# A change to a kernel

A Trainium2 kernel in raw Bass. Each change is traced through the code before it is run; then its result is given, and at the end why.

## The inputs

From the reference program:

~~~python
kernel_name = 'mk_conv_preact_d4_conv_nchw128_r4_c3ca42'
~~~

The reference program's inputs, by name, type and shape:

~~~text
x: float32 [4, 32, 16, 16]
L0_conv_w1: float32 [8, 32]
L0_conv_b1: float32 [8]
L0_conv_bn_gamma: float32 [8]
L0_conv_bn_beta: float32 [8]
L0_conv_bn_mean: float32 [8]
L0_conv_bn_var: float32 [8]
L0_conv_w2: float32 [49, 8]
L0_conv_b2: float32 [49]
L1_conv_conv1_w: float32 [32, 32, 3, 3]
L1_conv_conv1_b: float32 [32]
L1_conv_bn1_g: float32 [32]
L1_conv_bn1_b: float32 [32]
L1_conv_bn1_m: float32 [32]
L1_conv_bn1_v: float32 [32]
L1_conv_off_w: float32 [18, 32, 3, 3]
L1_conv_off_b: float32 [18]
L1_conv_dconv_w: float32 [32, 32, 3, 3]
L1_conv_dconv_b: float32 [32]
L1_conv_bn2_g: float32 [32]
L1_conv_bn2_b: float32 [32]
L1_conv_bn2_m: float32 [32]
L1_conv_bn2_v: float32 [32]
L2_conv_w_d: float32 [5, 32, 32, 1, 9]
L2_conv_w_u: float32 [5, 32, 32, 1, 9]
L2_conv_w_r: float32 [5, 32, 32, 9, 1]
L2_conv_w_l: float32 [5, 32, 32, 9, 1]
L3_conv_gn_weight: float32 [32]
L3_conv_gn_bias: float32 [32]
L3_conv_w1: float32 [64, 32]
L3_conv_b1: float32 [64]
L3_conv_w2: float32 [32, 64]
L3_conv_b2: float32 [32]
~~~

## The kernel

This version passes the check below. Parts that the changes do not touch are left out, as marked.

~~~python
from contextlib import ExitStack
import concourse.bass as bass
from concourse import mybir
F32 = mybir.dt.float32
BF16 = mybir.dt.bfloat16
ALU = mybir.AluOpType
ACT = mybir.ActivationFunctionType
AX = mybir.AxisListType
B, C, H, W = 4, 32, 16, 16
P = B * C
HW = H * W
Q = 32
RANK = 8
K7 = 7
FILTERS = RANK + 1
HALO7 = 8 + K7 - 1
ROWS7 = 11
UNITS7 = 5
HID_BANKS = (1, 2, 0, 1)
TAPS = 9
PAD = H + 2
OFFS = 2 * TAPS * B
NB = 3
STEPS = 20
LANE = 4 * H
DOTS = 4
ROUND = 12582912.0
KNN = 9
LINE = 96
LINES = 3
G = LINES * B
SPAN = LINE * LINES
VAR, GAMMA, BIAS, MEAN, BETA = (NB * i for i in range(5))
W1R = 5 * NB
GN_W, GN_B, FFN_B2, FFN_B1, EPS, OFF_B = (W1R + RANK * B + i for i in range(6))
NPAR = OFF_B + OFFS
C_AVG, C_PAIR, C_NORM, C_DOTS = 0, P, 2 * P, 2 * P + B
C_BASE = C_DOTS + DOTS * DOTS * B
C_IOTA = C_BASE + 2 * OFFS
NCST = C_IOTA + 16
PARTS3 = 3 * KNN * B
CB_EYE, CB_NEG, CB_COUNT, CB_TAP, CB_ONE = 0, LINE, 2 * LINE, 2 * LINE + KNN * B, 2 * LINE + KNN * (B + G)
NCB = CB_ONE + LINE
W_CONV, W_OFF, W_DEF = 0, TAPS * P, TAPS * P + TAPS * OFFS
NW1 = W_DEF + TAPS * P
WARM = (9, 16, 12, 14, 10, 4)
SPREAD3 = ((3, 0), (7, 8), (4, 2), (5, 4), (6, 6))
DOTS_FIRST = 2
MIX_FIRST = 6
HAT_GROUPS = ((0, 1), (1, 3), (3, 6), (6, 9))
POOL_UNITS = {(0, 1), (1, 1), (5, 1), (7, 1)}
ABS_AT = (1, 3)
VECTOR_DRAINS = {19, 27, 33, 35}
def pieces(step):
    r = H // 2 ** (5 - step % 5)
    if step // 5 % 2:
        r = (H - r) % H
    return [(r, 0, H - r)] + ([(0, H - r, r)] if r else [])
def updates(steps):
    return sum(len(pieces(n)) for n in range(steps))
def build(nc, x_d, par_d, ident_d, taps_d, wa_d, wb_d, wc_d, cst_d, sel_d, sel0_d, cb_d, out_d):
    with ExitStack() as ctx:
        def sb(name, shape, dt=F32):
            return ctx.enter_context(nc.sbuf_tensor(name, shape, dt))
        def sem(name):
            return ctx.enter_context(nc.semaphore(name))
        def view(ap, *dims):
            return bass.AP(ap.tensor, ap.offset, [list(ap.ap[0])] + [list(d) for d in dims])
        ps = ctx.enter_context(nc.psum_tensor("ps", [P, 8, 512], F32))
        par = sb("par", [P, NPAR])
        ident = sb("ident", [P, P])
        cst = sb("cst", [P, NCST])
        sel = sb("sel", [PARTS3, KNN * P], BF16)
        cb = sb("cb", [P, NCB], BF16)
        taps7 = sb("taps7", [P, FILTERS, HALO7, W])
        sel0 = sb("sel0", [3 * Q, RANK * P], BF16)
        zeros = sb("zeros", [P, 512], BF16)
        wa = sb("wa", [P, NW1])
        wband = sb("wband", [P, STEPS, 12, C])
        wc = sb("wc", [P, 4 * P])
        bnstd = sb("bnstd", [P, NB])
        bnscale = sb("bnscale", [P, NB])
        bnrec = sb("bnrec", [P, NB])
        bnshift = sb("bnshift", [P, NB])
        bnt = sb("bnt", [P, NB])
        x0 = sb("x0", [P, HW])
        x1 = sb("x1", [P, HW])
        x2 = sb("x2", [P, HW])
        x3 = sb("x3", [P, HW])
        st6 = sb("st6", [P, 5, 6])
        mv = sb("mv", [P, 5, 2])
        std = sb("std", [P, 5])
        rstd = sb("rstd", [P, 5])
        g0 = sb("g0", [P, HW])
        g0t = sb("g0t", [P, 2, P])
        f0 = sb("f0", [Q, HW])
        fr0 = sb("fr0", [Q, 2, HW])
        fparts = sb("fparts", [3 * Q, HW], BF16)
        hid = sb("hid", [P, RANK, HW])
        prod3 = sb("prod3", [P, 2 * UNITS7, HW])
        prod0 = prod3[:, :, :].rearrange("p (u r) n -> p u r n", r=2)
        part0 = sb("part0", [P, 8, HW])
        g1p = sb("g1p", [P, PAD, PAD])
        a1x = sb("a1x", [P, 3, PAD * W])
        base = sb("base", [P, 2, OFFS])
        base0 = sb("base0", [P, 2, 2 * B, 16])
        pos = sb("pos", [P, 2, OFFS])
        hats = sb("hats", [P, 2, TAPS, 2 * B, 16])
        mixed = sb("mixed", [P, 2, TAPS * P])
        st = sb("st", [P, 2, 2, B, HW])
        s = sb("s", [P, 2, 2, B, HW])
        r1 = sb("r1", [P, HW])
# ... lines 113 to 124 left out
        kn = sb("kn", [P, SPAN], BF16)
# ... lines 126 to 146 left out
        x_loaded, par_loaded, ident_loaded = sem("x_loaded"), sem("par_loaded"), sem("ident_loaded")
        taps_loaded, late_taps_loaded, sel0_loaded = sem("taps_loaded"), sem("late_taps_loaded"), sem("sel0_loaded")
        wa_loaded, band_zeroed, band_loaded = sem("wa_loaded"), sem("band_zeroed"), sem("band_loaded")
        cst_loaded, wc_loaded, stored = sem("cst_loaded"), sem("wc_loaded"), sem("stored")
        v_step, a_step, g_step = sem("v_step"), sem("a_step"), sem("g_step")
        bn_std, zeros_ready = sem("bn_std"), sem("zeros_ready")
        bn_ready, borders_zeroed = sem("bn_ready"), sem("borders_zeroed")
        var_ready, std_ready = sem("var_ready"), sem("std_ready")
        g0_ready, g0_turned, g0t_ready = sem("g0_ready"), sem("g0_turned"), sem("g0t_ready")
        f_done, f_ready, fparts_ready = sem("f_done"), sem("f_ready"), sem("fparts_ready")
        hid_done, hid_ready, filt_done = sem("hid_done"), sem("hid_ready"), sem("filt_done")
        prod0_ready, fold0_ready, sum0_ready = sem("prod0_ready"), sem("fold0_ready"), sem("sum0_ready")
        g1_ready, conv_done, a1_ready = sem("g1_ready"), sem("conv_done"), sem("a1_ready")
        a1_left, a1_right, off_done = sem("a1_left"), sem("a1_right"), sem("off_done")
        base_ready = sem("base_ready")
        mixed_done, mixed_ready = sem("mixed_done"), sem("mixed_ready")
        pos_ready, own_dist_ready, dist_ready = sem("pos_ready"), sem("own_dist_ready"), sem("dist_ready")
        absd_ready, hats_ready = sem("absd_ready"), sem("hats_ready")
        prod_v, prod_g = sem("prod_v"), sem("prod_g")
        turned, drained_a, drained_v = sem("turned"), sem("drained_a"), sem("drained_v")
        sampled, r1_ready, x2_ready = sem("sampled"), sem("r1_ready"), sem("x2_ready")
        g2_ready = sem("g2_ready")
# ... lines 169 to 179 left out
        kn_ready, above_ready, rank_done = sem("kn_ready"), sem("above_ready"), sem("rank_done")
# ... lines 181 to 188 left out
        def group_of(k):
            return next(c for c, (k0, k1) in enumerate(HAT_GROUPS) if k0 <= k < k1)
        def hat_group(c):
            k0, k1 = HAT_GROUPS[c]
            return view(hats[:, 0, k0, 0, 0:1], (TAPS * 8 * 16, 2), (16, 8 * (k1 - k0)), (1, 16))
        def distances(c):
            k0, k1 = HAT_GROUPS[c]
            return (view(pos[:, 0, 8 * k0:8 * k0 + 1], (OFFS, 2), (1, 8 * (k1 - k0)), (0, 16)),
                    view(cst[:, C_IOTA:C_IOTA + 1], (0, 2), (0, 8 * (k1 - k0)), (1, 16)))
        def flat_group(c):
            k0, k1 = HAT_GROUPS[c]
            return view(hats[:, 0, k0, 0, 0:1], (TAPS * 8 * 16, 2), (1, 128 * (k1 - k0)))
        def inner(padded):
            return padded[:, 1:1 + H, 1:1 + W]
        def rows(flat):
            return flat.rearrange("p (h w) -> p h w", w=W)
        g3v = g3p[:, :].rearrange("p (h w) -> p h w", w=PAD)
        def to_columns(b, j):
            return (view(g2[Q * b:Q * b + Q, j:j + 1], (4, 4), (W, H)),
                    view(yt[Q * j:Q * j + Q, b, 0:1], (H, 4), (1, H)))
        def to_rows(pair, j, i):
            return (view(yt[Q * j:Q * j + Q, 2 * pair, i:i + 1], (LANE, 2), (H, 4), (4, 4)),
                    view(ytb[Q * i:Q * i + Q, 2 * pair, j:j + 1], (LANE, 2), (4, 4), (W, 4)))
        def to_image(b, i):
            return (view(ytb[Q * i:Q * i + Q, b, 0:1], (W, 4), (1, W)),
                    view(t3[Q * b:Q * b + Q, W * i:W * i + 1], (4 * W, 4), (1, W)))
        def moves(pair, engine):
            share = {"vector": (0, 4), "scalar": (4, 7), "gpsimd": (7, 8)}[engine]
            return [(2 * pair + n // 4, n % 4) for n in range(*share)]
        def turns(pair, engine):
            share = {"vector": (0, 9), "scalar": (9, 14), "gpsimd": (14, 16)}[engine]
            return [(pair, n // 4, n % 4) for n in range(*share)]
        block = ctx.enter_context(nc.Block())
        @block.sync
        def _(sp):
            sp.dma_start(x0[:, :], x_d).then_inc(x_loaded, 16)
            sp.dma_start(par[:, :], par_d).then_inc(par_loaded, 16)
            sp.dma_start(ident[:, :], ident_d).then_inc(ident_loaded, 16)
            sp.dma_start(taps7[:, 0:4, :, :], taps_d[:, 0:4, :, :]).then_inc(taps_loaded, 16)
            sp.dma_start(sel0[:, :], sel0_d).then_inc(sel0_loaded, 16)
            sp.dma_start(taps7[:, 4:FILTERS, :, :], taps_d[:, 4:FILTERS, :, :]).then_inc(late_taps_loaded, 16)
            sp.dma_start(cst[:, :], cst_d).then_inc(cst_loaded, 16)
            sp.dma_start(wa[:, 0:W_DEF], wa_d[:, 0:W_DEF]).then_inc(wa_loaded, 16)
            sp.dma_start(wa[:, W_DEF:NW1], wa_d[:, W_DEF:NW1]).then_inc(wa_loaded, 16)
            sp.wait_ge(band_zeroed, 1)
            for a in range(4):
                sp.dma_start(wband[Q * a:Q * a + Q, :, a:a + TAPS, :], wb_d).then_inc(band_loaded, 16)
            sp.dma_start(wc[:, :], wc_d).then_inc(wc_loaded, 16)
            sp.dma_start(sel[:, :], sel_d).then_inc(wc_loaded, 16)
            sp.dma_start(cb[:, :], cb_d).then_inc(wc_loaded, 16)
            sp.wait_ge(y_ready, 1)
            sp.dma_start(out_d, y[:, :]).then_inc(stored, 16)
            sp.wait_ge(stored, 16)
        @block.gpsimd
        def _(g):
            own = [0]
            def step(ins):
                own[0] += 1
                ins.then_inc(g_step, 1)
                g.wait_ge(g_step, own[0])
            for a in range(4):
                part = slice(Q * a, Q * a + Q)
                if a > 0:
                    g.memset(wband[part, :, 0:a, :], 0.0).then_inc(g_step, 1)
                    own[0] += 1
                if a < 3:
                    g.memset(wband[part, :, a + TAPS:12, :], 0.0).then_inc(g_step, 1)
                    own[0] += 1
            g.wait_ge(g_step, own[0])
            g.memset(g1p[:, :, :], 0.0).then_inc(band_zeroed, 1)
            g.memset(a1x[:, :, :], 0.0).then_inc(g_step, 1)
            g.memset(avp[:, :, :], 0.0).then_inc(g_step, 1)
            own[0] += 2
            g.wait_ge(g_step, own[0])
            g.memset(kn[:, :], 1.0).then_inc(g_step, 1)
            g.memset(norms0[:, :], 0.0).then_inc(g_step, 1)
            own[0] += 2
            g.wait_ge(g_step, own[0])
            g.memset(dots0[:, :], 0.0).then_inc(borders_zeroed, 1)
            g.wait_ge(prod0_ready, 1)
            step(g.tensor_tensor(part0[:, 1, :], part0[:, 0, :], prod0[:, 0, 0, :], ALU.add))
            g.wait_ge(prod0_ready, 2)
            step(g.tensor_tensor(part0[:, 2, :], part0[:, 1, :], prod0[:, 1, 0, :], ALU.add))
            step(g.tensor_tensor(part0[:, 3, :], part0[:, 2, :], prod0[:, 1, 1, :], ALU.add))
            g.wait_ge(fold0_ready, 1)
            g.tensor_tensor(part0[:, 5, :], part0[:, 3, :], part0[:, 4, :], ALU.add).then_inc(sum0_ready, 1)
            g.wait_ge(cst_loaded, 16)
            g.wait_ge(par_loaded, 16)
            step(g.tensor_tensor(base[:, :, :], cst[:, C_BASE:C_BASE + 2 * OFFS].rearrange("p (a b) -> p a b", a=2),
                                 view(par[:, OFF_B:OFF_B + 1], (0, 2), (1, OFFS)), ALU.add))
            g.tensor_tensor(base0[:, :, :, :], view(base[:, 0, 0:1], (OFFS, 2), (1, 2 * B), (0, 16)),
                            view(cst[:, C_IOTA:C_IOTA + 1], (0, 2), (0, 2 * B), (1, 16)),
                            ALU.subtract).then_inc(base_ready, 1)
            g.wait_ge(pos_ready, 1)
            def distance(c):
                dist, grid = distances(c)
                g.tensor_tensor(hat_group(c), dist, grid, ALU.subtract).then_inc(dist_ready, 1)
            def multiply(k, half):
                g.wait_ge(hats_ready, group_of(k) + 1)
                if k >= 2:
                    g.wait_ge(turned, 4 * (k - 1))
                g.tensor_tensor(
                    st[:, k % 2, half, :, :].rearrange("p b (y x) -> p b y x", x=W),
                    view(hats[:, half, k, 0, 0:1], (16, B), (1, H), (0, W)),
                    view(hats[:, half, k, B, 0:1], (16, B), (0, H), (1, W)), ALU.mult).then_inc(prod_g, 1)
            distance(1)
            units = sorted(POOL_UNITS)
# ... lines 296 to 301 left out
            for pair in range(2):
                for b, j in moves(pair, "gpsimd"):
                    src, dst = to_columns(b, j)
                    g.tensor_copy(dst, src).then_inc(y_laid[pair], 1)
            for pair in range(2):
                g.wait_ge(pair_updated[pair], updates(STEPS // 2))
                for turn in turns(pair, "gpsimd"):
                    src, dst = to_rows(*turn)
                    g.tensor_copy(dst, src).then_inc(y_laid[pair], 1)
            for pair in range(2):
                g.wait_ge(pair_updated[pair], updates(STEPS))
                for b, i in moves(pair, "gpsimd"):
                    src, dst = to_image(b, i)
                    g.tensor_copy(dst, src).then_inc(t_laid, 1)
            g.wait_ge(g3_ready, 1)
            g.wait_ge(g3p_ready, 3)
            g.tensor_tensor(maps[:, 4, 0:305], g3p[:, 0:305], g3p[:, 19:324], ALU.mult).then_inc(map_g, 1)
            g.wait_ge(av_ready, 1)
            g.tensor_tensor(rows(lap[:, 1, :]), avp[:, 1:1 + H, 0:W], avp[:, 1:1 + H, 2:2 + W],
                            ALU.add).then_inc(lap_ready, 1)
            g.wait_ge(gn_ready, 1)
            g.tensor_scalar(rows(gnout[:, :]), g3v[:, 1:1 + H, 1:1 + W], gn[:, 3:4], par[:, GN_B:GN_B + 1],
                            ALU.mult, ALU.add).then_inc(gnout_ready, 1)
            g.wait_ge(df_ready, 1)
            step(g.tensor_scalar(df[:, 1, :], df[:, 0, :], 7.0, ROUND, ALU.mult, ALU.add))
            g.tensor_scalar(view(kn[:, 0:1], (PAD, H), (1, W)), rows(df[:, 1, :]), ROUND - 1.0, float(KNN),
                            ALU.subtract, ALU.min).then_inc(kn_ready, 1)
            g.wait_ge(gnout_ready, 1)
            g.wait_ge(p3_ready, 2)
# ... lines 331 to 334 left out
        def _(a):
            def norm_std(n):
                a.wait_ge(var_ready, n + 1)
                a.activation(std[:, n:n + 1], mv[:, n, 1:2], ACT.Sqrt,
                             bias=par[:, EPS:EPS + 1]).then_inc(std_ready, 1)
            a.wait_ge(par_loaded, 16)
            a.activation(bnstd[:, :], par[:, VAR:VAR + NB], ACT.Sqrt,
                         bias=par[:, EPS:EPS + 1]).then_inc(bn_std, 1)
            norm_std(0)
            a.wait_ge(bn_ready, 1)
            a.wait_ge(f_done, 1)
            a.activation(f0[:, :], ps[0:Q, 0, 0:HW], ACT.Relu, bias=bnshift[0:Q, 0:1],
                         scale=bnscale[0:Q, 0:1]).then_inc(f_ready, 1)
            a.activation(fparts[0:Q, :], ps[0:Q, 0, 0:HW], ACT.Relu, bias=bnshift[0:Q, 0:1],
                         scale=bnscale[0:Q, 0:1]).then_inc(f_ready, 1)
            for i in range(4):
                a.wait_ge(hid_done, i + 1)
                a.activation(hid[:, 2 * i:2 * i + 2, :].rearrange("p r n -> p (r n)"), ps[:, HID_BANKS[i], :],
                             ACT.Copy).then_inc(hid_ready, 1)
            norm_std(1)
            a.wait_ge(borders_zeroed, 1)
            a.wait_ge(conv_done, 1)
            a.activation(a1x[:, 1, W:W + HW], ps[:, 0, 0:HW], ACT.Relu, bias=bnshift[:, 1:2],
                         scale=bnscale[:, 1:2]).then_inc(a1_ready, 1)
            a.wait_ge(a1_ready, 1)
            a.activation(rows(a1x[:, 2, W:W + HW])[:, :, 0:W - 1], rows(a1x[:, 1, W:W + HW])[:, :, 1:W],
                         ACT.Copy).then_inc(a1_left, 1)
            def mixed_out(n):
                a.wait_ge(mixed_done, n + 1)
                a.activation(mixed[:, n // 3, 384 * (n % 3):384 * (n % 3) + 384], ps[:, 1 + n, 0:384],
                             ACT.Copy).then_inc(mixed_ready, 1)
            def hat(c):
                a.wait_ge(absd_ready, c + 1)
                a.activation(flat_group(c), flat_group(c), ACT.Relu, bias=1.0).then_inc(hats_ready, 1)
            mixed_out(0)
            hat(0)
# ... lines 371 to 375 left out
            for e in range(4 * TAPS):
# ... lines 377 to 386 left out
                a.activation(s[:, k % 2, kb, 2 * pair:2 * pair + 2, :], ps[:, 1 + e % 6, :],
                             ACT.Copy).then_inc(drained_a, 1)
            a.wait_ge(sampled, 2 * TAPS)
            a.activation(r1[:, :], ps[:, 0, 0:HW], ACT.Relu, bias=bnshift[:, 2:3],
                         scale=bnscale[:, 2:3]).then_inc(r1_ready, 1)
            norm_std(2)
            a.wait_ge(g2_ready, 1)
            for pair in range(2):
                for b, j in moves(pair, "scalar"):
                    src, dst = to_columns(b, j)
                    a.activation(dst, src, ACT.Copy).then_inc(y_laid[pair], 1)
            for pair in range(2):
                a.wait_ge(pair_updated[pair], updates(STEPS // 2))
                for turn in turns(pair, "scalar"):
                    src, dst = to_rows(*turn)
                    a.activation(dst, src, ACT.Copy).then_inc(y_laid[pair], 1)
            for pair in range(2):
                a.wait_ge(pair_updated[pair], updates(STEPS))
                for b, i in moves(pair, "scalar"):
                    src, dst = to_image(b, i)
                    a.activation(dst, src, ACT.Copy).then_inc(t_laid, 1)
            norm_std(3)
            a.wait_ge(g3_ready, 1)
            a.wait_ge(g3p_ready, 3)
            a.activation(maps[:, 0, :], g3p[:, :], ACT.Square).then_inc(sq_ready, 1)
            a.wait_ge(avg_done, 1)
            a.activation(inner(avp), rows(ps[:, 0, 0:HW]), ACT.Copy).then_inc(av_ready, 1)
            a.wait_ge(norms_done, 1)
            a.activation(norms0[:, 0:PAD * PAD], ps[0:B, 7, 0:PAD * PAD], ACT.Copy).then_inc(norms0_ready, 1)
            a.wait_ge(gn_paired, 1)
            a.activation(gn[:, 1:2], ps[:, 5, 0:1], ACT.Sqrt, bias=par[:, EPS:EPS + 1]).then_inc(gn_std, 1)
            a.wait_ge(norms_turned, 1)
            a.activation(nn[:, :, :].rearrange("p k g -> p (k g)"), ps[0:LINE, 0, 0:KNN * G],
                         ACT.Sqrt).then_inc(nn_ready, 1)
            a.wait_ge(dots_done, 1)
            a.activation(dots0[:, 0:PAD * PAD], ps[0:DOTS * B, 1, 0:PAD * PAD], ACT.Copy).then_inc(dots0_ready, 1)
            a.wait_ge(sim_ready, 3)
            a.activation(ex[:, :, :], sim[:, :, :], ACT.Exp).then_inc(ex_ready, 1)
# ... lines 425 to 427 left out
            a.activation(hff[:, 0, :], ps[:, 0, 0:HW], ACT.Relu,
                         bias=par[:, FFN_B1:FFN_B1 + 1]).then_inc(h_a, 1)
        @block.vector
        def _(v):
            own = [0]
            def step(ins):
                own[0] += 1
                ins.then_inc(v_step, 1)
                v.wait_ge(v_step, own[0])
            def stats(n, image):
                step(v.bn_stats(st6[:, n, :], image))
                v.bn_aggr(mv[:, n, :], st6[:, n, :]).then_inc(var_ready, 1)
            def rstd_of(n):
                v.wait_ge(std_ready, n + 1)
                step(v.reciprocal(rstd[:, n:n + 1], std[:, n:n + 1]))
            def normed(n, out, image, signal):
                v.wait_ge(var_ready, n + 1)
                rstd_of(n)
                v.tensor_scalar(out, image, mv[:, n, 0:1], rstd[:, n:n + 1], ALU.subtract,
                                ALU.mult).then_inc(signal, 1)
            v.memset(zeros[:, :], 0.0).then_inc(zeros_ready, 1)
            v.wait_ge(x_loaded, 16)
            stats(0, x0[:, :])
# ... lines 451 to 464 left out
            v.tensor_tensor(fparts[2 * Q:3 * Q, :], fr0[:, 0, :], fr0[:, 1, :],
                            ALU.subtract).then_inc(fparts_ready, 1)
            v.wait_ge(filt_done, 1)
            step(v.tensor_tensor(part0[:, 0, :], ps[:, 3, 0:HW], x0[:, :], ALU.add))
            v.wait_ge(hid_ready, 1)
            v.tensor_tensor(prod0[:, 0, 0, :], ps[:, 3, HW:2 * HW], hid[:, 0, :], ALU.mult).then_inc(prod0_ready, 1)
            for i in range(1, UNITS7):
                n = 2 if i < UNITS7 - 1 else 1
                v.wait_ge(filt_done, i + 1)
                v.wait_ge(hid_ready, min(i + 1, 4))
                v.tensor_tensor(prod0[:, i, 0:n, :], ps[:, 3 + i, 0:n * HW].rearrange("p (a b) -> p a b", a=n),
                                hid[:, 2 * i - 1:2 * i - 1 + n, :], ALU.mult).then_inc(prod0_ready, 1)
                if i == 2:
                    v.wait_ge(prod0_ready, 3)
                    v.tensor_tensor(part0[:, 4, :], prod0[:, 2, 0, :], prod0[:, 2, 1, :],
                                    ALU.add).then_inc(fold0_ready, 1)
            v.wait_ge(prod0_ready, UNITS7 - 1)
            step(v.tensor_tensor(part0[:, 6, :], prod0[:, 3, 0, :], prod0[:, 3, 1, :], ALU.add))
            v.wait_ge(prod0_ready, UNITS7)
            step(v.tensor_tensor(part0[:, 7, :], part0[:, 6, :], prod0[:, 4, 0, :], ALU.add))
            v.wait_ge(sum0_ready, 1)
            step(v.tensor_tensor(x1[:, :], part0[:, 7, :], part0[:, 5, :], ALU.add))
            stats(1, x1[:, :])
            v.wait_ge(borders_zeroed, 1)
            normed(1, inner(g1p), rows(x1[:, :]), g1_ready)
            v.wait_ge(band_loaded, 64)
            for n in range(0, STEPS, 5):
                v.tensor_scalar(wband[:, n:n + 5, :, :], wband[:, n:n + 5, :, :], 2.0, None,
                                ALU.mult).then_inc(band_doubled, 1)
                if n == 0:
                    v.wait_ge(a1_ready, 1)
                    v.tensor_copy(rows(a1x[:, 0, W:W + HW])[:, :, 1:W],
                                  rows(a1x[:, 1, W:W + HW])[:, :, 0:W - 1]).then_inc(a1_right, 1)
            v.wait_ge(off_done, 1)
            v.wait_ge(base_ready, 1)
# ... lines 500 to 503 left out
            def minus_abs(c):
                if c in (0, 2):
                    v.wait_ge(own_dist_ready, c // 2 + 1)
                else:
                    v.wait_ge(dist_ready, c // 2 + 1)
                v.scalar_tensor_tensor(out=flat_group(c), in0=flat_group(c), scalar=-1.0, in1=flat_group(c), op0=ALU.mult,
                                       op1=ALU.min).then_inc(absd_ready, 1)
            def drain(e):
                k, kb, pair = e // 4, e // 2 % 2, e % 2
                v.wait_ge(turned, e + 1)
                if k >= 2:
                    v.wait_ge(sampled, 2 * (k - 2) + kb + 1)
                v.tensor_copy(s[:, k % 2, kb, 2 * pair:2 * pair + 2, :],
                              ps[:, 1 + e % 6, :].rearrange("p (a b) -> p a b", a=2)).then_inc(drained_v, 1)
            minus_abs(0)
            minus_abs(1)
            for k in range(TAPS):
                for half in range(2):
# ... lines 522 to 526 left out
                    v.tensor_tensor(
                        st[:, k % 2, half, :, :].rearrange("p b (y x) -> p b y x", x=W),
                        view(hats[:, half, k, 0, 0:1], (16, B), (1, H), (0, W)),
                        view(hats[:, half, k, B, 0:1], (16, B), (0, H), (1, W)), ALU.mult).then_inc(prod_v, 1)
                if k == 1:
                    v.wait_ge(pos_ready, 1)
                    dist, grid = distances(2)
                    v.tensor_tensor(hat_group(2), dist, grid, ALU.subtract).then_inc(own_dist_ready, 1)
                if k == ABS_AT[0] or k == ABS_AT[1]:
                    minus_abs(2 if k == ABS_AT[0] else 3)
# ... lines 537 to 547 left out
            for pair in range(2):
                for b, j in moves(pair, "vector"):
                    src, dst = to_columns(b, j)
                    v.tensor_copy(dst, src).then_inc(y_laid[pair], 1)
            for n in range(STEPS):
                tens = yt if n < STEPS // 2 else ytb
                for pair in range(2):
# ... lines 555 to 560 left out
                    if n == STEPS // 2 - 1:
                        v.wait_ge(pair_updated[pair], updates(STEPS // 2))
                        for turn in turns(pair, "vector"):
                            src, dst = to_rows(*turn)
                            v.tensor_copy(dst, src).then_inc(y_laid[pair], 1)
                    if n == STEPS - 1:
                        v.wait_ge(pair_updated[pair], updates(STEPS))
                        for b, i in moves(pair, "vector"):
                            src, dst = to_image(b, i)
                            v.tensor_copy(dst, src).then_inc(t_laid, 1)
            v.wait_ge(t_laid, 16)
            step(v.tensor_tensor(x3[:, :], t3[:, :], x2[:, :], ALU.add))
# ... lines 573 to 575 left out
            v.tensor_copy(view(g3v[:, 0, 1:2], (17 * PAD, 2), (1, W)),
                          view(g3v[:, 2, 1:2], (13 * PAD, 2), (1, W))).then_inc(g3p_ready, 1)
            v.tensor_copy(view(g3v[:, 1, 0:1], (PAD, H), (17, 2)),
                          view(g3v[:, 1, 2:3], (PAD, H), (13, 2))).then_inc(g3p_ready, 1)
            v.tensor_copy(view(g3v[:, 0, 0:1], (17 * PAD, 2), (17, 2)),
                          view(g3v[:, 2, 2:3], (13 * PAD, 2), (13, 2))).then_inc(g3p_ready, 1)
# ... lines 582 to 636 left out
            def part(n):
                return view(wparts[:, 0, n, 0:1], (B, KNN), (PARTS3, LINES), (1, B))
            v.tensor_tensor(wf[:, :, :].rearrange(four, b=B), wts[:, :, :].rearrange(four, b=B), every,
                            ALU.mult).then_inc(v_step, 1)
            own[0] += 1
            step(v.tensor_tensor(part(0), wts[:, :, :].rearrange(four, b=B), every, ALU.mult))
# ... lines 643 to 645 left out
            v.tensor_tensor(part(2), wrest[:, :, :].rearrange(four, b=B), part(1),
                            ALU.subtract).then_inc(wparts_ready, 1)
            at = [k // 3 * PAD + k % 3 for k in range(KNN)]
            for n, (bank, k) in enumerate(SPREAD3):
                v.wait_ge(wb_done, n + 1)
                if k == 8:
                    v.tensor_tensor(rows(prod3[:, 8, :]), rows(ps[:, bank, 0:HW]),
                                    view(g3p[:, at[8]:at[8] + 1], (PAD, H), (1, W)), ALU.mult).then_inc(p3_ready, 1)
                else:
                    v.tensor_tensor(prod3[:, k:k + 2, :].rearrange("p k (h w) -> p k h w", w=W),
                                    view(ps[:, bank, 0:1], (HW, 2), (W, H), (1, W)),
                                    view(g3p[:, at[k]:at[k] + 1], (at[k + 1] - at[k], 2), (PAD, H), (1, W)),
                                    ALU.mult).then_inc(p3_ready, 1)
            v.wait_ge(p3_ready, 5)
            step(v.tensor_tensor(sum3[:, 1, :], prod3[:, 6, :], prod3[:, 7, :], ALU.add))
# ... lines 661 to 665 left out
            v.tensor_scalar(hff[:, 1, :], ps[:, 2, 0:HW], par[:, FFN_B1:FFN_B1 + 1], 0.0,
                            ALU.add, ALU.max).then_inc(h_v, 1)
            v.wait_ge(xe_ready, 1)
            v.wait_ge(ffn_done, 1)
# ... lines 670 to 672 left out
        def _(t):
            def keep_warm(count, bank):
                for _ in range(count):
                    t.matmul(ps[:, bank, :], zeros[:, 0:P], zeros[:, :], start=True, stop=True)
# ... lines 677 to 683 left out
            last.then_inc(g0_turned, 1)
            t.matmul(ps[0:Q, 0, 0:HW], par[:, W1R:W1R + RANK * B], g0[:, :], start=True, stop=True).then_inc(f_done, 1)
            def filters(i):
                n = 2 if i < UNITS7 - 1 else 1
                out = ps[:, 3 + i, 0:n * HW].rearrange("p (r y x) -> p r y x", r=n, x=W)
                for half in range(2):
                    lo = 3 if half == 0 else 0
                    y0 = 0 if half == 0 else H - ROWS7
                    last = t.matmul(out[:, :, y0:y0 + ROWS7, :], g0t[:, half, :],
                                    taps7[:, 2 * i:2 * i + n, lo:lo + ROWS7, :],
                                    start=(half == 0), stop=(half == 1), skip_group_check=True)
                last.then_inc(filt_done, 1)
            def spread(i):
                if i == 3:
                    t.wait_ge(hid_ready, 1)
                for j in range(2):
                    r = 2 * i + j
                    last = t.matmul(ps[:, HID_BANKS[i], HW * j:HW * j + HW], sel0[:, P * r:P * r + P], fparts[:, :],
                                    start=True, stop=True)
                last.then_inc(hid_done, 1)
# ... lines 704 to 707 left out
            t.wait_ge(fparts_ready, 1)
            t.wait_ge(sel0_loaded, 16)
            for i in range(3):
                spread(i)
            t.wait_ge(late_taps_loaded, 16)
            filters(2)
            spread(3)
            filters(3)
            filters(4)
            def conv(out, image, col, width):
                for n in range(TAPS):
                    dy, dx = n // 3, n % 3
                    last = t.matmul(out, wa[:, col + width * n:col + width * n + width],
                                    image[:, dy:dy + H, dx:dx + W], start=(n == 0), stop=(n == TAPS - 1))
                return last
            t.wait_ge(hid_ready, 4)
            keep_warm(WARM[1], 1)
            t.wait_ge(wa_loaded, 32)
            t.wait_ge(g1_ready, 1)
            conv(ps[:, 0, 0:HW], g1p, W_CONV, P).then_inc(conv_done, 1)
            t.wait_ge(a1_ready, 1)
            for dx in (1, 0, 2):
                if dx == 0:
                    t.wait_ge(a1_right, 1)
                if dx == 2:
                    t.wait_ge(a1_left, 1)
                for dy in range(3):
                    col = W_OFF + OFFS * (3 * dy + dx)
                    for half in range(2):
# ... lines 737 to 743 left out
            def mix(n):
                half, c = n // 3, n % 3
                at = W + P * half
                t.matmul(ps[:, 1 + n, 0:384], a1x[:, 1, at:at + P],
                         wa[:, W_DEF + 384 * c:W_DEF + 384 * c + 384], start=True, stop=True).then_inc(mixed_done, 1)
            for n in range(MIX_FIRST):
                mix(n)
            def drained(e):
                v_count = sum(d <= e for d in VECTOR_DRAINS)
                if e in VECTOR_DRAINS:
                    t.wait_ge(drained_v, v_count)
                else:
                    t.wait_ge(drained_a, e + 1 - v_count)
            def products_of(k, half):
                done = [(i, h) for i in range(k + 1) for h in range(2) if (i, h) <= (k, half)]
                pool = sum(u in POOL_UNITS for u in done)
                if (k, half) in POOL_UNITS:
                    t.wait_ge(prod_g, pool)
                else:
                    t.wait_ge(prod_v, len(done) - pool)
            def turn_hats(k, kb, pair, halves):
                e = 4 * k + 2 * kb + pair
                for i in range(2):
                    for half in halves:
                        last = t.transpose(ps[:, 1 + e % 6, HW * i + P * half:HW * i + P * half + P],
                                           st[:, k % 2, half, 2 * pair + i, P * kb:P * kb + P], ident[:, :])
                if 1 in halves:
                    last.then_inc(turned, 1)
            def sample(k):
                for kb in range(2):
                    for pair in range(2):
                        drained(4 * k + 2 * kb + pair)
                    for b in range(B):
                        col = TAPS * C * b + C * k
                        last = t.matmul(ps[Q * b:Q * b + Q, 0, 0:HW], mixed[:, kb, col:col + C],
                                        s[:, k % 2, kb, b, :], start=(k == 0 and kb == 0),
                                        stop=(k == TAPS - 1 and kb == 1))
                    last.then_inc(sampled, 1)
# ... lines 782 to 826 left out
            t.matmul(ps[:, 0, 0:HW], cst[:, C_AVG:C_AVG + P], g3v[:, 1:1 + H, 1:1 + W],
                     start=True, stop=True).then_inc(avg_done, 1)
            t.wait_ge(sq_ready, 1)
            t.matmul(ps[0:B, 7, 0:324], cst[:, C_NORM:C_NORM + B], maps[:, 0, :], start=True,
                     stop=True).then_inc(norms_done, 1)
            def dots(m):
                t.wait_ge(*((map_v, m + 1) if m < 3 else (map_g, 1)))
                off = (1, PAD - 1, PAD, PAD + 1)[m]
                return t.matmul(ps[0:DOTS * B, 1, 0:324 - off],
                                cst[:, C_DOTS + DOTS * B * m:C_DOTS + DOTS * B * (m + 1)],
                                maps[:, 1 + m, 0:324 - off], start=(m == 0), stop=(m == DOTS - 1),
                                skip_group_check=True)
            for m in range(DOTS_FIRST):
                dots(m)
            t.wait_ge(gn_in, 1)
            t.matmul(ps[:, 5, 0:1], cst[:, C_PAIR:C_PAIR + P], gn[:, 0:1], start=True, stop=True).then_inc(gn_paired, 1)
            t.wait_ge(norms0_ready, 1)
            t.wait_ge(av_ready, 1)
# ... lines 845 to 855 left out
                     start=True, stop=False, skip_group_check=True)
            t.wait_ge(dots0_ready, 1)
            for k in range(DOTS + 1):
                for i in range(LINES):
                    at = LINE * i + k // 3 * PAD + k % 3
                    last = t.transpose(ps[0:LINE, 2, 48 * k + 16 * i:48 * k + 16 * i + 16], dots0[:, at:at + LINE],
                                       ident[0:DOTS * B, 0:DOTS * B])
            last.then_inc(dots_turned, 1)
            keep_warm(WARM[5], 7)
            t.wait_ge(kn_ready, 1)
            for i in range(LINES):
                t.matmul(view(ps[0:LINE, 6, B * i:B * i + 1], (G, KNN), (1, B)),
                         kn[:, LINE * i:LINE * i + LINE], cb[:, CB_COUNT:CB_COUNT + KNN * B],
                         start=False, stop=False, skip_group_check=True)
            for o in range(1, KNN):
                t.wait_ge(above_ready, o)
                n = (KNN - o) * G
                for out, sign in ((0, CB_EYE), (o * G, CB_NEG)):
                    last = t.matmul(ps[0:LINE, 6, out:out + n], cb[0:LINE, sign:sign + LINE],
                                    above[:, o - 1, 0:KNN - o, :].rearrange("p k g -> p (k g)"),
                                    start=False, stop=(o == KNN - 1), skip_group_check=True)
            last.then_inc(rank_done, 1)
            keep_warm(WARM[4], 7)
            t.wait_ge(sim_ready, 1)
            t.wait_ge(wparts_ready, 1)
# ... lines 881 to 897 left out
            for i, bank in ((0, 0), (1, 2)):
                t.matmul(ps[:, bank, 0:HW], wc[:, P * i:P * i + P], enh[:, :], start=True, stop=True).then_inc(h_done, 1)
            for i, ready in ((0, h_a), (1, h_v)):
                t.wait_ge(ready, 1)
# ... lines 902 to 904 left out
def kernel(**inputs):
# ... lines 906 to 911 left out
    def per_channel(a):
        return np.tile(a, B)[:, None]
    def per_map(a):
        return np.concatenate([np.repeat(a, B), np.ones(P - RANK * B, f32)])[:, None]
# ... lines 916 to 925 left out
    ] + [w1.reshape(P, RANK * B), per_channel(f['L3_conv_gn_weight']),
         per_channel(f['L3_conv_gn_bias']), per_channel(f['L3_conv_b2']),
         np.tile(f['L3_conv_b1'], 2)[:, None],
         np.full((P, 1), 1e-5, f32), np.tile(off_b, (P, 1))], 1)
    filt = np.concatenate([f['L0_conv_b2'][:, None], f['L0_conv_w2']], 1).reshape(K7, K7, FILTERS)
    taps = np.zeros((8, W, FILTERS, HALO7, W), f32)
    for n in range(8):
        for x in range(W):
            for xo in range(max(0, x - 3), min(W, x + 4)):
                taps[n, x, :, n:n + K7, xo] = filt[::-1, x - xo + 3, :].T
    wa = np.zeros((B, C, NW1), f32)
    conv = wa[:, :, W_CONV:W_OFF].reshape(B, C, TAPS, B, C)
    off = np.zeros((B, C, TAPS, TAPS, 2, B), f32)
    conv = np.zeros((B, C, TAPS, B, C), f32)
    deform = np.zeros((B, C, B, TAPS, C), f32)
    for b in range(B):
        conv[b, :, :, b, :] = f['L1_conv_conv1_w'].reshape(C, C, TAPS).transpose(1, 2, 0)
        off[b, :, :, :, :, b] = f['L1_conv_off_w'].reshape(TAPS, 2, C, TAPS).transpose(2, 3, 0, 1)
        deform[b, :, b, :, :] = f['L1_conv_dconv_w'].reshape(C, C, TAPS).transpose(1, 2, 0)
    wa = np.concatenate([conv.reshape(P, -1), off.reshape(P, -1), deform.reshape(P, -1)], 1)
    wb = np.concatenate([f['L2_conv_' + n].reshape(5, C, C, TAPS) for n in ('w_d', 'w_u', 'w_r', 'w_l')])
    wb = wb[:, :, :, ::-1].transpose(2, 0, 3, 1)
    wc = np.zeros((P, 4, P), f32)
    for b in range(B):
        i, j = b // 2, b % 2
        wc[C * b:C * b + C, i, 64 * j:64 * j + 64] = f['L3_conv_w1'].T
        wc[64 * j:64 * j + 64, 2 + i, C * b:C * b + C] = f['L3_conv_w2'].T
    part = np.arange(P)
    cst = np.zeros((P, NCST), f32)
# ... lines 955 to 969 left out
    cb = np.zeros((P, NCB), f32)
    cb[:LINE, CB_EYE:CB_EYE + LINE] = np.eye(LINE)
    cb[:LINE, CB_NEG:CB_NEG + LINE] = -np.eye(LINE)
    for b in range(B):
        cb[C * b, CB_COUNT + b:CB_COUNT + KNN * B:B] = -1
    cb[0, CB_TAP:CB_TAP + KNN * G] = np.repeat(np.arange(KNN), G)
    cb[0, CB_ONE:CB_ONE + LINE] = 1
    sel0 = np.zeros((3, RANK * B, RANK, P), f32)
    for r in range(RANK):
        sel0[:, B * r + part // C, r, part] = 1
    arrays = {'x': f['x'].reshape(P, HW), 'par': par, 'ident': np.eye(P, dtype=f32),
              'taps': taps.reshape(P, FILTERS, HALO7, W), 'wa': wa, 'wb': wb, 'wc': wc.reshape(P, -1), 'cst': cst,
              }
    arrays = {f'in_{k}': np.ascontiguousarray(v, dtype=f32) for k, v in arrays.items()}
    for k, v in (('sel', sel.reshape(PARTS3, -1)), ('sel0', sel0.reshape(3 * Q, -1)), ('cb', cb)):
        arrays['in_' + k] = v.astype(ml_dtypes.bfloat16)
    nc = bacc.Bacc("TRN2", target_bir_lowering=False, num_devices=1)
    args = [nc.dram_tensor(k, a.shape, F32 if a.dtype == f32 else BF16, kind="ExternalInput").ap()
            for k, a in arrays.items()]
    out = nc.dram_tensor("out", (P, HW), F32, kind="ExternalOutput").ap()
    build(nc, *args, out)
# ... lines 991 to 993 left out
~~~

## The check

Each version is built for the chip and then run in the instruction-level simulator with its race detector on. The run must end, and the outputs must be finite and agree with the reference within bounds. A version can fail by a data race, a semaphore race, a deadlock, NaN or inf, wrong values, a read of memory that it has not written, or a refusal by the build. The simulator fills memory that was never written with NaN and refuses most reads of bytes that still belong to an earlier tile.

## Change 1, to the kernel above

~~~diff
--- before.py
+++ after.py
@@ -41,12 +41,13 @@
 PARTS3 = 3 * KNN * B
 CB_EYE, CB_NEG, CB_COUNT, CB_TAP, CB_ONE = 0, LINE, 2 * LINE, 2 * LINE + KNN * B, 2 * LINE + KNN * (B + G)
 NCB = CB_ONE + LINE
-W_CONV, W_OFF, W_DEF = 0, TAPS * P, TAPS * P + TAPS * OFFS
+W_OFF, W_DEF = 0, TAPS * OFFS
 NW1 = W_DEF + TAPS * P
-WARM = (9, 16, 12, 14, 10, 4)
+WARM = (9, 16, 12, 14, 9, 3)
 SPREAD3 = ((3, 0), (7, 8), (4, 2), (5, 4), (6, 6))
 DOTS_FIRST = 2
 MIX_FIRST = 6
+IMAGE_SHARE = {"vector": (0, 5), "scalar": (5, 9), "gpsimd": (9, 12)}
 HAT_GROUPS = ((0, 1), (1, 3), (3, 6), (6, 9))
 POOL_UNITS = {(0, 1), (1, 1), (5, 1), (7, 1)}
 ABS_AT = (1, 3)
@@ -58,7 +59,7 @@
     return [(r, 0, H - r)] + ([(0, H - r, r)] if r else [])
 def updates(steps):
     return sum(len(pieces(n)) for n in range(steps))
-def build(nc, x_d, par_d, ident_d, taps_d, wa_d, wb_d, wc_d, cst_d, sel_d, sel0_d, cb_d, out_d):
+def build(nc, x_d, par_d, ident_d, taps_d, wconv_d, wa_d, wb_d, wc_d, cst_d, sel_d, sel0_d, cb_d, out_d):
     with ExitStack() as ctx:
         def sb(name, shape, dt=F32):
             return ctx.enter_context(nc.sbuf_tensor(name, shape, dt))
@@ -76,6 +77,7 @@
         sel0 = sb("sel0", [3 * Q, RANK * P], BF16)
         zeros = sb("zeros", [P, 512], BF16)
         wa = sb("wa", [P, NW1])
+        wconv = sb("wconv", [3 * C, 3 * C])
         wband = sb("wband", [P, STEPS, 12, C])
         wc = sb("wc", [P, 4 * P])
         bnstd = sb("bnstd", [P, NB])
@@ -100,7 +102,8 @@
         prod3 = sb("prod3", [P, 2 * UNITS7, HW])
         prod0 = prod3[:, :, :].rearrange("p (u r) n -> p u r n", r=2)
         part0 = sb("part0", [P, 8, HW])
-        g1p = sb("g1p", [P, PAD, PAD])
+        g1x = sb("g1x", [3 * C, B, PAD * W])
+        nmr1 = sb("nmr1", [P, 1])
         a1x = sb("a1x", [P, 3, PAD * W])
         base = sb("base", [P, 2, OFFS])
         base0 = sb("base0", [P, 2, 2 * B, 16])
@@ -156,7 +159,8 @@
         f_done, f_ready, fparts_ready = sem("f_done"), sem("f_ready"), sem("fparts_ready")
         hid_done, hid_ready, filt_done = sem("hid_done"), sem("hid_ready"), sem("filt_done")
         prod0_ready, fold0_ready, sum0_ready = sem("prod0_ready"), sem("fold0_ready"), sem("sum0_ready")
-        g1_ready, conv_done, a1_ready = sem("g1_ready"), sem("conv_done"), sem("a1_ready")
+        norm1_ready, nmr1_ready, g1_laid = sem("norm1_ready"), sem("nmr1_ready"), sem("g1_laid")
+        conv_done, a1_ready = sem("conv_done"), sem("a1_ready")
         a1_left, a1_right, off_done = sem("a1_left"), sem("a1_right"), sem("off_done")
         base_ready = sem("base_ready")
         mixed_done, mixed_ready = sem("mixed_done"), sem("mixed_ready")
@@ -212,6 +216,14 @@
         def to_image(b, i):
             return (view(ytb[Q * i:Q * i + Q, b, 0:1], (W, 4), (1, W)),
                     view(t3[Q * b:Q * b + Q, W * i:W * i + 1], (4 * W, 4), (1, W)))
+        def to_taps(b, dx):
+            frm, to = max(dx - 1, 0), max(1 - dx, 0)
+            n = W - abs(dx - 1)
+            return (rows(x1[Q * b:Q * b + Q, :])[:, :, frm:frm + n],
+                    rows(g1x[C * dx:C * dx + C, b, W:W + HW])[:, :, to:to + n])
+        def images(engine):
+            share = IMAGE_SHARE[engine]
+            return [(n // 3, n % 3) for n in range(*share)]
         def moves(pair, engine):
             share = {"vector": (0, 4), "scalar": (4, 7), "gpsimd": (7, 8)}[engine]
             return [(2 * pair + n // 4, n % 4) for n in range(*share)]
@@ -228,6 +240,7 @@
             sp.dma_start(sel0[:, :], sel0_d).then_inc(sel0_loaded, 16)
             sp.dma_start(taps7[:, 4:FILTERS, :, :], taps_d[:, 4:FILTERS, :, :]).then_inc(late_taps_loaded, 16)
             sp.dma_start(cst[:, :], cst_d).then_inc(cst_loaded, 16)
+            sp.dma_start(wconv[:, :], wconv_d).then_inc(wa_loaded, 16)
             sp.dma_start(wa[:, 0:W_DEF], wa_d[:, 0:W_DEF]).then_inc(wa_loaded, 16)
             sp.dma_start(wa[:, W_DEF:NW1], wa_d[:, W_DEF:NW1]).then_inc(wa_loaded, 16)
             sp.wait_ge(band_zeroed, 1)
@@ -255,7 +268,7 @@
                     g.memset(wband[part, :, a + TAPS:12, :], 0.0).then_inc(g_step, 1)
                     own[0] += 1
             g.wait_ge(g_step, own[0])
-            g.memset(g1p[:, :, :], 0.0).then_inc(band_zeroed, 1)
+            g.memset(g1x[:, :, :], 0.0).then_inc(band_zeroed, 1)
             g.memset(a1x[:, :, :], 0.0).then_inc(g_step, 1)
             g.memset(avp[:, :, :], 0.0).then_inc(g_step, 1)
             own[0] += 2
@@ -272,6 +285,12 @@
             step(g.tensor_tensor(part0[:, 3, :], part0[:, 2, :], prod0[:, 1, 1, :], ALU.add))
             g.wait_ge(fold0_ready, 1)
             g.tensor_tensor(part0[:, 5, :], part0[:, 3, :], part0[:, 4, :], ALU.add).then_inc(sum0_ready, 1)
+            g.wait_ge(norm1_ready, 1)
+            for b, dx in images("gpsimd"):
+                src, dst = to_taps(b, dx)
+                g.tensor_scalar(dst, src, mv[Q * b:Q * b + Q, 1, 0:1], rstd[Q * b:Q * b + Q, 1:2],
+                                ALU.subtract, ALU.mult).then_inc(g1_laid, 1)
+            g.wait_ge(g1_laid, 3 * B)
             g.wait_ge(cst_loaded, 16)
             g.wait_ge(par_loaded, 16)
             step(g.tensor_tensor(base[:, :, :], cst[:, C_BASE:C_BASE + 2 * OFFS].rearrange("p (a b) -> p a b", a=2),
@@ -353,6 +372,11 @@
                              ACT.Copy).then_inc(hid_ready, 1)
             norm_std(1)
             a.wait_ge(borders_zeroed, 1)
+            a.wait_ge(nmr1_ready, 1)
+            for b, dx in images("scalar"):
+                src, dst = to_taps(b, dx)
+                a.activation(dst, src, ACT.Identity, bias=nmr1[Q * b:Q * b + Q, :],
+                             scale=rstd[Q * b:Q * b + Q, 1:2]).then_inc(g1_laid, 1)
             a.wait_ge(conv_done, 1)
             a.activation(a1x[:, 1, W:W + HW], ps[:, 0, 0:HW], ACT.Relu, bias=bnshift[:, 1:2],
                          scale=bnscale[:, 1:2]).then_inc(a1_ready, 1)
@@ -486,7 +510,15 @@
             step(v.tensor_tensor(x1[:, :], part0[:, 7, :], part0[:, 5, :], ALU.add))
             stats(1, x1[:, :])
             v.wait_ge(borders_zeroed, 1)
-            normed(1, inner(g1p), rows(x1[:, :]), g1_ready)
+            v.wait_ge(std_ready, 2)
+            v.reciprocal(rstd[:, 1:2], std[:, 1:2]).then_inc(norm1_ready, 1)
+            v.wait_ge(norm1_ready, 1)
+            v.scalar_tensor_tensor(out=nmr1[:, :], in0=mv[:, 1, 0:1], scalar=-1.0, in1=rstd[:, 1:2],
+                                   op0=ALU.mult, op1=ALU.mult).then_inc(nmr1_ready, 1)
+            for b, dx in images("vector"):
+                src, dst = to_taps(b, dx)
+                v.tensor_scalar(dst, src, mv[Q * b:Q * b + Q, 1, 0:1], rstd[Q * b:Q * b + Q, 1:2],
+                                ALU.subtract, ALU.mult).then_inc(g1_laid, 1)
             v.wait_ge(band_loaded, 64)
             for n in range(0, STEPS, 5):
                 v.tensor_scalar(wband[:, n:n + 5, :, :], wband[:, n:n + 5, :, :], 2.0, None,
@@ -714,17 +746,15 @@
             spread(3)
             filters(3)
             filters(4)
-            def conv(out, image, col, width):
-                for n in range(TAPS):
-                    dy, dx = n // 3, n % 3
-                    last = t.matmul(out, wa[:, col + width * n:col + width * n + width],
-                                    image[:, dy:dy + H, dx:dx + W], start=(n == 0), stop=(n == TAPS - 1))
-                return last
             t.wait_ge(hid_ready, 4)
             keep_warm(WARM[1], 1)
-            t.wait_ge(wa_loaded, 32)
-            t.wait_ge(g1_ready, 1)
-            conv(ps[:, 0, 0:HW], g1p, W_CONV, P).then_inc(conv_done, 1)
+            t.wait_ge(wa_loaded, 48)
+            t.wait_ge(g1_laid, 3 * B)
+            for dy in range(3):
+                for b in range(B):
+                    last = t.matmul(ps[Q * b:Q * b + Q, 0, 0:HW], wconv[:, C * dy:C * dy + C],
+                                    g1x[:, b, W * dy:W * dy + HW], start=(dy == 0), stop=(dy == 2))
+            last.then_inc(conv_done, 1)
             t.wait_ge(a1_ready, 1)
             for dx in (1, 0, 2):
                 if dx == 0:
@@ -862,12 +892,13 @@
                                        ident[0:DOTS * B, 0:DOTS * B])
             last.then_inc(dots_turned, 1)
             keep_warm(WARM[5], 7)
-            t.wait_ge(kn_ready, 1)
-            for i in range(LINES):
-                t.matmul(view(ps[0:LINE, 6, B * i:B * i + 1], (G, KNN), (1, B)),
-                         kn[:, LINE * i:LINE * i + LINE], cb[:, CB_COUNT:CB_COUNT + KNN * B],
-                         start=False, stop=False, skip_group_check=True)
             for o in range(1, KNN):
+                if o == 5:
+                    t.wait_ge(kn_ready, 1)
+                    for i in range(LINES):
+                        t.matmul(view(ps[0:LINE, 6, B * i:B * i + 1], (G, KNN), (1, B)),
+                                 kn[:, LINE * i:LINE * i + LINE], cb[:, CB_COUNT:CB_COUNT + KNN * B],
+                                 start=False, stop=False, skip_group_check=True)
                 t.wait_ge(above_ready, o)
                 n = (KNN - o) * G
                 for out, sign in ((0, CB_EYE), (o * G, CB_NEG)):
@@ -933,16 +964,13 @@
         for x in range(W):
             for xo in range(max(0, x - 3), min(W, x + 4)):
                 taps[n, x, :, n:n + K7, xo] = filt[::-1, x - xo + 3, :].T
-    wa = np.zeros((B, C, NW1), f32)
-    conv = wa[:, :, W_CONV:W_OFF].reshape(B, C, TAPS, B, C)
     off = np.zeros((B, C, TAPS, TAPS, 2, B), f32)
-    conv = np.zeros((B, C, TAPS, B, C), f32)
     deform = np.zeros((B, C, B, TAPS, C), f32)
     for b in range(B):
-        conv[b, :, :, b, :] = f['L1_conv_conv1_w'].reshape(C, C, TAPS).transpose(1, 2, 0)
         off[b, :, :, :, :, b] = f['L1_conv_off_w'].reshape(TAPS, 2, C, TAPS).transpose(2, 3, 0, 1)
         deform[b, :, b, :, :] = f['L1_conv_dconv_w'].reshape(C, C, TAPS).transpose(1, 2, 0)
-    wa = np.concatenate([conv.reshape(P, -1), off.reshape(P, -1), deform.reshape(P, -1)], 1)
+    wa = np.concatenate([off.reshape(P, -1), deform.reshape(P, -1)], 1)
+    wconv = f['L1_conv_conv1_w'].transpose(3, 1, 2, 0).reshape(3 * C, 3 * C)
     wb = np.concatenate([f['L2_conv_' + n].reshape(5, C, C, TAPS) for n in ('w_d', 'w_u', 'w_r', 'w_l')])
     wb = wb[:, :, :, ::-1].transpose(2, 0, 3, 1)
     wc = np.zeros((P, 4, P), f32)
@@ -978,7 +1006,7 @@
     for r in range(RANK):
         sel0[:, B * r + part // C, r, part] = 1
     arrays = {'x': f['x'].reshape(P, HW), 'par': par, 'ident': np.eye(P, dtype=f32),
-              'taps': taps.reshape(P, FILTERS, HALO7, W), 'wa': wa, 'wb': wb, 'wc': wc.reshape(P, -1), 'cst': cst,
+              'taps': taps.reshape(P, FILTERS, HALO7, W), 'wconv': wconv, 'wa': wa, 'wb': wb, 'wc': wc.reshape(P, -1), 'cst': cst,
               }
     arrays = {f'in_{k}': np.ascontiguousarray(v, dtype=f32) for k, v in arrays.items()}
     for k, v in (('sel', sel.reshape(PARTS3, -1)), ('sel0', sel0.reshape(3 * Q, -1)), ('cb', cb)):
~~~

### Trace

1. Hunks in order.
- Constants: `W_CONV` goes, `W_OFF, W_DEF = 0, 648`, `NW1 = 1800`; two `WARM` counts shrink; `IMAGE_SHARE` is new.
- `build` gains `wconv_d`; `wconv` is [96, 96] fp32.
- `g1p` becomes `g1x` [96, 4, 288]; `nmr1` [128, 1] is new.
- `g1_ready` is replaced by `norm1_ready`, `nmr1_ready`, `g1_laid`.
- Helpers `to_taps` and `images`.
- Sync: a third DMA on `wa_loaded`.
- GpSimd: memset of `g1x`; three `tensor_scalar` writes into it.
- Scalar: four Identity activations into `g1x`.
- Vector: `rstd[:, 1:2]`, `nmr1`, five `tensor_scalar` writes.
- Tensor: the convolution becomes 12 matmuls into bank 0.
- Tensor: the `kn` matmuls into bank 6 move to `o == 5`.
- Host: `wa` loses the conv block; `wconv` joins `arrays`.

2. Argument order and loads. `arrays` runs x, par, ident, taps, wconv, wa, wb, wc, cst, then sel, sel0, cb, matching `build`. `wa` on the host has 9·9·2·4 = 648 plus 4·9·32 = 1152 columns, 1800 = `NW1`. Three DMAs add 16 each to `wa_loaded`. Could a partial count release the TensorEngine? `t.wait_ge(wa_loaded, 48)` is the full total and the only printed wait on it. SBUF shrinks: `wa` loses 4608 bytes per partition; `g1x` adds 4608 − 1296, `wconv` 384, `nmr1` 4.

3. Shares. `images` maps n to (n // 3, n % 3). Vector n = 0..4: (0,0), (0,1), (0,2), (1,0), (1,1). Scalar n = 5..8: (1,2), (2,0), (2,1), (2,2). GpSimd n = 9..11: (3,0), (3,1), (3,2). All twelve (b, dx) pairs appear once; `g1_laid` ends at 5 + 4 + 3 = 12 = `3 * B`. Both waits on it, on GpSimd and TensorE, ask for 12, which only all increments together meet.

4. `to_taps` by hand. dx = 0: frm 0, to 1, n 15; output column x holds input x − 1, column 0 stays zero. dx = 1: frm 0, to 0, n 16. dx = 2: frm 1, to 0, n 15; output x holds input x + 1, column 15 stays zero. The destination `g1x[32dx:32dx+32, b, 16:272]` fills padded rows 1..16; rows 0 and 17 keep the memset. Each pair has its own partition block and b plane, so the three engines write disjoint bytes.

5. Is the memset ordered before those writes? `g.memset(g1x...)` increments `band_zeroed`, not `g_step`, so `borders_zeroed` does not name it directly. After it come the memsets of `a1x` and `avp` with `g.wait_ge(g_step, own[0])`, again for `kn` and `norms0`, then the `dots0` memset raises `borders_zeroed`. The Trainium skill, GPSIMD Engine Reference, says the queue is in order per Q7 core, an instruction completes when all eight cores are done, and consecutive Pool instructions are no barrier between cores. The `a1x` memset spans 128 partitions, so every core has passed its share of the `g1x` memset before that increment, and the explicit wait follows. Scalar and Vector both hold `wait_ge(borders_zeroed, 1)` ahead of their writes. A direct chain also exists for the later readers of `band_loaded`, but the Vector wait on it comes after the writes and does not help here. GpSimd's own writes sit behind its two `g_step` waits.

6. Vector's new lines. `std[:, 1:2]` is written by `norm_std(1)`, the second increment of `std_ready`; `v.wait_ge(std_ready, 2)` covers it. `mv[:, 1, :]` comes from `bn_aggr` with `var_ready`; the removed `normed` carried `v.wait_ge(var_ready, 2)`. Is `mv` now read unordered? Scalar waits `var_ready >= 2` before the Sqrt that raises `std_ready` to 2, so the order holds through that chain. `v.wait_ge(norm1_ready, 1)` separates the reciprocal from its same-engine readers. The removed `step` dropped one `v_step` increment and one `own[0]` count together, so later `step` values still agree. `nmr1` = (mean · −1) · rstd, both inputs starting at partition 0.

7. Scalar and GpSimd reads. Scalar waits `nmr1_ready >= 1`; that instruction issued after `norm1_ready`, which covers `rstd`, and `x1` was closed by `step(...)` earlier on Vector. It computes rstd · x − mean · rstd, the same normalisation up to rounding. GpSimd waits `norm1_ready`, covering `rstd`, `mv` and `x1`. Is there a cycle? Vector needs `sum0_ready`, raised before GpSimd's new wait, and `base_ready` only after its own five writes; Scalar waits `conv_done` after its four. No wait depends on a later one.

8. Legality of the partition shifts. Input and both pointer scalars start at partition 32b, the output at 32dx, each 32 partitions wide and quadrant-aligned, all fp32 in SBUF. For (1,0) on Vector: inputs 32..63, output 0..31. For (3,2) on GpSimd: inputs 96..127, output 64..95. The Trainium skill, VectorE: DVE Perf Modes, describes outputs and inputs by their separate start quadrants, and the refusal it names is for SBUF inputs whose starts differ; here they agree. For a two-scalar `tensor_scalar` on GpSimd or an Identity with pointer operands writing another quadrant, the Trainium skill does not say; this remains a build risk. Identity is a filler function in the table sets.

9. The convolution. The host weight [o, c, ky, kx] with `transpose(3, 1, 2, 0)` gives [kx, c, ky, o]: row 32·kx + c, column 32·ky + o. `wconv[:, 32dy:32dy+32]` is K = 96, M = 32. `g1x[:, b, 16dy:16dy+256]` is K = 96, N = 256, last end 288; output row y reads padded row y + dy, input row y + dy − 1. Both operands start at partition 0. Four groups are open at once in bank 0: dy = 0 starts b = 0..3, dy = 1 adds, dy = 2 stops. Does b = 1's start clear b = 0's bits? The Trainium skill, PSUM — Partial Sum Buffer, limits the clearing to the quadrants written, and each b has its own quadrant 32b. Matmuls complete in order, so the increment on `last` covers all twelve. The earlier Scalar reads of bank 0 are behind `t.wait_ge(hid_ready, 4)`, which stays.

10. The moved `kn` matmuls. Bank 6 is opened by a `start=True, stop=False` matmul whose output lines are left out. Before, `kn` came second; now o = 1..4 add first: o = 1 writes columns 0..95 and 12..107, together all 108. Everything is `start=False`, so each column either adds or is overwritten on first touch; the sum of small integer terms does not depend on order. `stop` still falls at o = 8, after the moved block. `t.wait_ge(kn_ready, 1)` moves with the read. Did that wait also guard anything for o = 1..4? Those read `cb` and `above`, the latter behind `above_ready`; `cb` is read under the same earlier waits, partly left out. `kn_ready` depends on `df_ready` from Vector, which already had to arrive before `rank_done`, so delaying the wait adds no cycle. The `WARM` changes alter only counts of zero matmuls into bank 7.

11. Weighing. The printed lines show no certain fault. Possible ones, by order met: a refusal of the quadrant-shifted GpSimd or Scalar operands; then a race report on the `g1x` memset; then a refusal of the interleaved groups without `skip_group_check`. The riskiest new access is the three-engine write of `g1x`, closed by `wait_ge(borders_zeroed, 1)` before it and `t.wait_ge(g1_laid, 3 * B)` after it. The forecast is a pass.

Verdict before the run: it passes the check (chance of passing: 77 in 100).

### Result

The version passed the check.

## Why change 1 passed

A near version failed with a data race:

~~~text
RaceCondition: Serialization hazard (Pool instruction with Q7 core 0 reading SBUF partitions 96-111 then Pool instruction with Q7 core 6 reading SBUF partitions 96-111): the earlier instruction is Pool instruction #24 and engine Pool is only synchronized with Pool instructions through #21 when the current instruction issues; two Q7 cores both reading, or both writing, the same 16 SBUF partitions at the same time can corrupt data and hang the Pool engine (seen on trn2 hardware). Make the Pool engine wait for the earlier instruction's completion before it issues the current one.
Earlier instruction:
[cut]
~~~

From that version to this one:

~~~diff
--- before.py
+++ after.py
@@ -291,4 +291,5 @@
                 g.tensor_scalar(dst, src, mv[Q * b:Q * b + Q, 1, 0:1], rstd[Q * b:Q * b + Q, 1:2],
                                 ALU.subtract, ALU.mult).then_inc(g1_laid, 1)
+            g.wait_ge(g1_laid, 3 * B)
             g.wait_ge(cst_loaded, 16)
             g.wait_ge(par_loaded, 16)
~~~

The most fragile place is GpSimd's new loop. `images("gpsimd")` gives (3,0), (3,1), (3,2): three `tensor_scalar` instructions whose inputs `x1`, `mv` and `rstd` start at partition 96 and span 32 partitions. Q7 cores are counted from the operand's start partition, so core 0 reads partitions 96-111, as the message says.

The next Pool instruction, `g.tensor_tensor(base[:, :, :], ...)`, starts at partition 0 and spans 128 partitions. There core 6 reads 96-111 (16·6 = 96). The earlier instruction's text is cut, but the numbers fit this pair: Pool is synchronized through #21 and the earlier instruction is #24, three further on, which matches the three instructions of the loop after the `part0[:, 5, :]` add that `norm1_ready` covers through `sum0_ready`. The one line that differs stands between the loop and the `base` add.

The rule comes from the message: two Q7 cores both reading, or both writing, the same 16 partitions at once can corrupt data and hang the engine, so Pool must wait for the earlier instruction's completion.

`g.wait_ge(g1_laid, 3 * B)` supplies the wait: 12 = 5 + 4 + 3 is reached only after all three Pool writes complete. `cst_loaded` and `par_loaded` count DMAs and say nothing about Pool. In the earlier kernel the instruction before `base` was the 128-partition `part0[:, 5, :]` add, with the same core map. Within the loop all three reads start at 96, so no two cores share a group. On a chip: not run.

The trace in hindsight. Steps 3, 6 and 9 carried the forecast: twelve pairs, `g1_laid` ending at 12, one quadrant per group in bank 0. The trace missed the purpose of `g.wait_ge(g1_laid, 3 * B)` on GpSimd: step 3 checked only its count, step 8 treated the partition shift as a question of legality, and step 11 ranked the `g1x` writes riskiest. The Pool neighbour writing `base` was not examined. The result settles, for the build and the simulator, the shifted GpSimd and Scalar operands, the groups without `skip_group_check`, and the `g1x` memset order. Step 10 rested on left-out lines for the opening of bank 6 and the `cb` waits.

To carry over. When a change adds GpSimd instructions whose operands start at a partition other than 0, map the Q7 cores from that start and compare with the neighbouring Pool instructions. Where different cores read, or write, the same 16 partitions, a wait or an explicit drain that covers the earlier instruction's completion must stand between them, even for two reads of different tensors.
